# Counting nonzeros independently of the marks, moving a feature memset to the vector engine, and finishing the last row in two halves

A Trainium2 kernel in raw Bass, reviewed for correctness before it was run.

## The reference

~~~python
import numpy as np
import jax
import jax.numpy as jnp
def _softmax(x, axis=-1):
    return jax.nn.softmax(x, axis=axis)
def _gelu(x):
    return jax.nn.gelu(x, approximate=True)
def _silu(x):
    return jax.nn.silu(x)
def _sigmoid(x):
    return jax.nn.sigmoid(x)
def _layernorm(x, axis=-1, eps=1e-05):
    m = jnp.mean(x, axis=axis, keepdims=True)
    v = jnp.var(x, axis=axis, keepdims=True)
    return (x - m) / jnp.sqrt(v + eps)
def _scatter_add(tgt, idx, src, axis=0):
    return tgt.at[idx].add(src)
def _segment_sum(src, seg, n):
    return jax.ops.segment_sum(src, seg, n)
kernel_name = 'mk_adj_resnorm_d2_adj_r2_7e97f9'
def setup_inputs(seed: int=0):
    np.random.seed(seed)
    _w = jnp.asarray
    def _rec_inputs():
        import jax
        import jax.numpy as jnp
        _gk = jax.random.key(seed)
        x = -0.000929 + 1 * jax.random.normal(jax.random.fold_in(_gk, 1), (8192, 64), jnp.float32)
        _w = (1.0 + jnp.arange(8192, dtype=jnp.float32)) ** (-0.5)
        _w = _w / _w.mean()
        _pij = jnp.clip(0.000244141 * _w[:, None] * _w[None, :], 0.0, 1.0)
        _a = jax.random.uniform(jax.random.fold_in(_gk, 2), (8192, 8192)) < _pij
        _af = _a.astype(jnp.float32)
        adj = _af
        return (x, adj)
    x, adj = _rec_inputs()
    def _L0_gnn_setup():
        import jax, jax.numpy as jnp
        import numpy as np
        N, D_IN, D_OUT = (8192, 64, 64)
        AVG_DEG = 32.0
        L2_EPS = 1e-12
        key = jax.random.key(seed)
        kx, ka, kw, kb = jax.random.split(key, 4)
        X = jax.random.normal(kx, (N, D_IN), dtype=jnp.float32)
        adj = (jax.random.uniform(ka, (N, N)) < AVG_DEG / N).astype(jnp.float32)
        bound = 1.0 / np.sqrt(2 * D_IN)
        W = jax.random.uniform(kw, (2 * D_IN, D_OUT), dtype=jnp.float32, minval=-bound, maxval=bound)
        b = jax.random.uniform(kb, (D_OUT,), dtype=jnp.float32, minval=-bound, maxval=bound)
        return {'X': X, 'adj': adj, 'W': W, 'b': b}
    _L0_gnn_all = _L0_gnn_setup()
    _L0_gnn_in = {k: v for k, v in _L0_gnn_all.items() if k in ('W', 'b')}
    del _L0_gnn_all
    def _L1_gnn_setup():
        import jax, jax.numpy as jnp
        import numpy as np
        HOP = 2
        N = 8192
        HIDDEN = 64
        key = jax.random.key(seed)
        k1, k2, k3 = jax.random.split(key, 3)
        user_embs = jax.random.normal(k1, (N, HIDDEN), dtype=jnp.float32)
        adj = jax.random.uniform(k2, (N, N), dtype=jnp.float32)
        limit = float(np.sqrt(6.0 / (2 * HIDDEN + HIDDEN)))
        W = jax.random.uniform(k3, (HOP, 2 * HIDDEN, HIDDEN), dtype=jnp.float32, minval=-limit, maxval=limit)
        return {'user_embs': user_embs, 'adj': adj, 'W': W}
    _L1_gnn_all = _L1_gnn_setup()
    _L1_gnn_in = {k: v for k, v in _L1_gnn_all.items() if k in ('W',)}
    del _L1_gnn_all
    return {'x': x, 'adj': adj, 'L0_gnn_W': _L0_gnn_in['W'], 'L0_gnn_b': _L0_gnn_in['b'], 'L1_gnn_W': _L1_gnn_in['W']}
def reference(x, adj, L0_gnn_W, L0_gnn_b, L1_gnn_W):
    import jax
    import jax.numpy as jnp
    def _L0_gnn_ref(X, adj, W, b):
        import jax, jax.numpy as jnp
        import numpy as np
        N, D_IN, D_OUT = (8192, 64, 64)
        AVG_DEG = 32.0
        L2_EPS = 1e-12
        deg = jnp.clip(jnp.sum(adj, axis=1, keepdims=True) + 1.0, 1.0, None)
        h_neigh = (adj @ X + X) / deg
        concat = jnp.concatenate([X, h_neigh], axis=1)
        z = concat @ W + b
        out = jax.nn.relu(z)
        norm = jnp.linalg.norm(out, axis=1, keepdims=True)
        return out / jnp.maximum(norm, L2_EPS)
    def _L1_gnn_ref(user_embs, adj, W):
        import jax, jax.numpy as jnp
        import numpy as np
        HOP = 2
        N = 8192
        HIDDEN = 64
        x = user_embs
        for k in range(HOP):
            agg = adj @ x
            x = jnp.tanh(jnp.concatenate([agg, x], axis=1) @ W[k])
        return x
    x = _layernorm(x + _L0_gnn_ref(x, adj, L0_gnn_W, L0_gnn_b), axis=-1)
    x = _layernorm(x + _L1_gnn_ref(x, adj, L1_gnn_W), axis=-1)
    return x
_drawn_inputs = setup_inputs
def setup_inputs(seed=0):
    import zlib
    import numpy as np
    out = dict(_drawn_inputs(seed))
    spreads = {}
    factors = {}
    for name, (base, spread) in spreads.items():
        noise = np.random.default_rng([zlib.crc32(name.encode()), seed]).standard_normal(out[name].shape)
        drawn = base * np.exp(spread * noise) if base else spread * noise
        out[name] = jnp.asarray(drawn.astype(out[name].dtype))
    for name, factor in factors.items():
        out[name] = (out[name] * factor).astype(out[name].dtype)
    return out
~~~

## The kernel before

This version passed the check below.

Parts that the change does not touch are left out, as marked.

~~~python
from contextlib import ExitStack
import concourse.bass as bass
from concourse import mybir
ALU = mybir.AluOpType
ACT = mybir.ActivationFunctionType
AX = mybir.AxisListType
F32 = mybir.dt.float32
BF16 = mybir.dt.bfloat16
F8 = mybir.dt.float8e4
F32R = mybir.dt.float32r
U8 = mybir.dt.uint8
U32 = mybir.dt.uint32
P = 128
N = 8192
D = 64
BLK = 1024
NB = N // BLK
TB = BLK // P
HALF = BLK // 2
QH = TB // 2
NW = BLK // 16
STEPS = 2 * NB
ALL = STEPS * NB
XHI, XMID, XLO, YLO, YHI, YMID, PARTS = 0, 64, 128, 192, 256, 320, 384
GROUPS = 3
ORDERS = [[7, 6, 5, 4, 3, 2, 1, 0], [7, 6, 5, 4, 3, 2, 1, 0], [7, 6, 0, 5, 4, 3, 2, 1], [7, 6, 0, 5, 4, 1, 3, 2],
          [7, 0, 6, 1, 5, 2, 4, 3], [7, 0, 1, 6, 2, 3, 5, 4], [7, 0, 1, 2, 6, 3, 4, 5], [7, 0, 1, 2, 3, 4, 5, 6]]
ACC_ONE = {7: 2, 6: 1, 5: 0, 4: 1, 3: 0, 2: 1, 1: 0, 0: 1}
ACC_TWO = 2
LAST_ROWS = [7, 0, 6, 1, 5, 2, 4, 3]
ROWS = list(range(NB - 1, -1, -1)) + LAST_ROWS
def halves(row, col, one, two):
    return [(row, col, h, one, two) for h in range(2)]
def unit_order():
    units = []
    for row, col, one, two in [(6, 6, 1, 0), (5, 5, 1, 0), (7, 7, 1, 0), (6, 7, 1, 0), (5, 6, 1, 0), (5, 7, 1, 0),
                               (6, 7, 0, 1), (5, 7, 0, 1), (4, 4, 1, 0), (5, 6, 0, 1)]:
        units += halves(row, col, one, two)
    for row in range(4, -1, -1):
        if row < 4:
            units += halves(row, row, 1, 0)
        for col in range(NB - 1, row, -1):
            units += halves(row, col, 1, 1)
    for row in LAST_ROWS:
        for col in list(range(1, row + 1)) + [0]:
            units += halves(row, col, 0, 1)
    return units
UNITS = unit_order()
NU = len(UNITS)
THIRD = min(u for u, unit in enumerate(UNITS) if unit[4] and unit[1] <= unit[0])
AHEAD = 3
def sums_of(unit):
    row, col, h, one, two = unit
    sums = []
    if one:
        sums.append(("one", row))
    if two:
        sums.append(("two" if col > row else "low", row))
    return sums
OPENED, CLOSED = {}, {}
# ... lines 61 to 66 left out
SAVED = {}
# ... lines 68 to 73 left out
def saved_before(sum, h):
    least = 0
    for (other, half), count in SAVED.items():
        if half == h and acc_of(other) == acc_of(sum) and CLOSED[other, half] < OPENED[sum, h]:
            least = max(least, count)
    return least
def last_of(k):
    kind = "one" if k < NB else "low"
    return CLOSED[(kind, ROWS[k]), 1]
OWN_AFTER = [6, 9, 15] + [min(last_of(k) + 2, NU - 1) for k in range(3, 2 * NB)]
UPPER_AFTER = [None, 16, 21] + [last_of(k) + 2 for k in range(3, NB)]
TURN_AFTER = [3, 7, 11, 17] + [last_of(k) + (6 if k < NB else 3) for k in range(3, 2 * NB - 1)]
ADD_AFTER = []
for _k in range(2 * NB):
    _at = OWN_AFTER[_k] + 3
    if _k > NB:
        _at = max(_at, ADD_AFTER[-1] + 4)
    ADD_AFTER.append(_at)
MASK_Y_AFTER = {3: 9, 2: 16, 1: 22, 0: 34}
HIGH_PARTS = 0xFFFFF000
USES_1 = 1 + TB
EPI_END = USES_1 * (NB - 1) + 1 + TB // 2
TURN_STEP = 12
LN_EPS = 1e-5
L2_EPS = 1e-12
def gnn_kernel(nc, x, adj, w0, b0, w1, out):
    adj_t = adj.rearrange("(j q p) (i c) -> j i p q c", q=TB, p=P, c=BLK)
    out_t = out.rearrange("(j t p) d -> j p t d", t=TB, p=P)
    with ExitStack() as ctx:
        def sb(name, shape, dt):
            return ctx.enter_context(nc.sbuf_tensor(name, shape, dt))
        def psum(name, shape, dt):
            return ctx.enter_context(nc.psum_tensor(name, shape, dt))
        def sem(name):
            return ctx.enter_context(nc.semaphore(name))
# ... lines 109 to 129 left out
        x2_low = over("x2_low", feats_at[2], [P, 2, TB, P])
        def pair_of(high, mid, low, J):
            return high[:, J - 4] if J >= 4 else mid[:, J - 2] if J >= 2 else low[:, J]
        def y_pair(J):
            return pair_of(y_high, y_mid, y_low, J)
        def x2_pair(J):
            return pair_of(x2_high, x2_mid, x2_low, J)
        zpart = sb("zpart", [P, NB, TB * D], F32)
        agg = [sb(f"agg{g}", [P, BLK], F32) for g in range(GROUPS)]
        featT = sb("featT", [P, HALF], F32)
        src = sb("src", [P, TB * D], F32)
        z = sb("z", [P, TB * D], F32)
        twos = sb("twos", [P, 2, TB * 4, NW], U8)
        kept_y = twos[:, 0].rearrange("p a n -> p (a n)").bitcast(F32)
        sq = agg[0][:, 0:TB * D]
        rest = agg[1][:, 0:TB * D]
        nonzero = sb("nonzero", [P, NB * TB, NB], F32)
        result = nc.alloc_sbuf_tensor_at("result", [P, 2, TB * D], F32, offset=packed_at + 2 * TB * NW)
        y_sum = agg[2][:, 0:TB * D]
        y_kept = agg[2][:, TB * D:2 * TB * D]
        x2_kept = nonzero[:, :, :].rearrange("p t i -> p (t i)")
        x1_sum = src[:, :]
        sq_out = x2_kept
        def twos_of(u):
            if u < THIRD:
                return twos[:, u % 2]
# ... lines 156 to 263 left out
        def pass_wait(eng):
            eng.sem_inc(passed, 1)
        def tiles(ap):
            return ap.rearrange("p (t d) -> p t d", d=D)
        def spread(ap):
            return ap.unsqueeze(2).to_broadcast([P, TB, D])
        def part(J, col):
            return feats[col // P][:, bass.ds(J * TB, TB), col % P:col % P + D]
        def bytes_of(J, I, h):
            width = TB * NW
            return packed[:, bass.ds(((J * NB + I) * 2 + h) * width, width)]
        def words_of(J, I, h):
            width = TB * NW
            ap = packed[:, bass.ds(((J * NB + I) * 2 + h) * width, width)].bitcast(U32)
            return ap.rearrange("p (a n) -> p a n", a=TB)
        C1 = 6
        BITS = 1 + 2 * QH
        CONSTS = 4
        WEIGHTS = 16 * 18
        GC = [22, 5, 12]
        CHECK = 6
        NT = N // P
        CHUNKS = N // BLK
        g_base = [3, 3 + GC[0] * NT, 3 + (GC[0] + GC[1]) * NT]
        def unless_binary(eng):
            eng.wait_ge(checked, CHECK)
            return eng.value_load(wrong_int[:, :], min_val=0, max_val=1 << 24)
# ... lines 291 to 295 left out
        def _(sp):
# ... lines 297 to 305 left out
                (w_y_self[0:D, 0, :], w1[0, D:2 * D, :]), (w_y_self[D:P, 1, :], w1[0, D:2 * D, :]),
                (w_x2_self[0:D, 0, :], w1[1, D:2 * D, :]), (w_x2_self[D:P, 1, :], w1[1, D:2 * D, :]),
                (bias[:, :], b0.rearrange("(a d) -> a d", a=1).to_broadcast([P, D])),
            ]
            for J in range(NB):
                for k, I in enumerate(ORDERS[J]):
                    for u in range(4):
                        if J + k > 0:
                            sp.wait_ge(counted, 4 * (J * NB + k) + (u - 3))
                        sp.dma_start(raw[:, u, :].rearrange("p (q c) -> p q c", q=2),
                                     adj_t[J, I, :, 2 * u:2 * u + 2, :]).then_inc(raw_landed[u], 16)
                        if J == 0 and u == 1 and k < NB - 1:
                            load_x(sp, ORDERS[0][k + 1])
                        if J == 0 and u == 3 and k > 0:
                            if k == 1:
                                sp.wait_ge(zeroed, 2)
                            for dst, src_ap in weights[3 * (k - 1):3 * k]:
                                sp.dma_start(dst, src_ap).then_inc(weights_landed, 16)
            for m, J in enumerate(LAST_ROWS[:-1]):
                sp.wait_ge(out_ready, m + 1)
                sp.dma_start(out_t[J], tiles(result[:, m % 2])).then_inc(out_stored[m % 2], 16)
            for half in range(2):
                sp.wait_ge(out_ready, NB + half)
                t = slice(TB // 2 * half, TB // 2 * (half + 1))
                sp.dma_start(out_t[LAST_ROWS[-1]][:, t, :], tiles(result[:, 1])[:, t]).then_inc(out_stored[1], 16)
            for n in range(2):
                sp.wait_ge(out_stored[n], 16 * (NB // 2 + n))
            with sp.If(unless_binary(sp) > 0):
                sp.wait_ge(unit_done, NU)
                sp.sem_inc(stored, 16)
                sp.dma_start(features[0][:, :, 0:D], x.rearrange("(t p) d -> p t d", p=P)).then_inc(x_landed, 16)
                for L in range(3):
                    with sp.Fori(0, NT) as J:
                        m = J + L * NT
                        for c in range(CHUNKS):
                            sp.wait_ge(turned_chunk, m * CHUNKS + (c + 1))
                            pass_wait(sp)
                            sp.dma_start(raw[:, c % 2, 0:BLK], adj[bass.ds(J * P, P), c * BLK:(c + 1) * BLK]
                                         ).then_inc(chunk_landed[c % 2], 16)
                        if L == 2:
                            sp.wait_ge(steps, J * GC[2] + (g_base[2] + GC[2]))
                            pass_wait(sp)
                            sp.dma_start(out[bass.ds(J * P, P), :], z[:, 0:D]).then_inc(stored, 16)
                sp.wait_ge(stored, 16 * (NT + 1))
        @block.scalar
        def _(act):
            load_x(act, ORDERS[0][0])
            def count_step(J, s):
                k, h = divmod(s, 2)
                for u in (2 * h, 2 * h + 1):
                    act.wait_ge(marked, J * 4 * NB + (4 * k + u + 1))
                    for q in range(2):
                        words = raw[:, u, q * BLK:(q + 1) * BLK]
                        tile, I = J * TB + (2 * u + q), ORDERS[J][k]
                        ins = act.activation(words, words.bitcast(U32), ACT.Sign,
                                             accum_out=nonzero[:, tile:tile + 1, I])
                    ins.then_inc(counted, 1)
            def save_acc(J, h):
                act.wait_ge(product_done, J * STEPS + STEPS - 1 + h)
                if h == 0 and J > 0:
                    act.wait_ge(x1_ready, J)
                    act.wait_ge(epi_drained, USES_1 * J)
                for g in range(GROUPS):
                    ins = act.activation(agg[g][:, h * HALF:(h + 1) * HALF], acc[g][:, h, :], ACT.Copy, scale=0.5)
                ins.then_inc(acc_saved, 1)
            def save_own(J):
                act.wait_ge(epi_filled, USES_1 * J + 1)
# ... lines 373 to 380 left out
            def low_bits(u):
# ... lines 382 to 388 left out
                out_ap = wide[:, u % AHEAD].rearrange("p a (g b n) -> p (a g) b n", b=2, n=NW)[:, :, 0, :]
                act.activation(out_ap, twos_of(u).bitcast(F8), ACT.Abs).then_inc(low_ready, 1)
            def save_turned(k):
                act.wait_ge(turned, k + 1)
# ... lines 393 to 395 left out
            def save_sum(key):
                (kind, row), h = key
                act.wait_ge(unit_done, CLOSED[key] + 1)
                k = NB - 1 - row if kind != "low" else NB + LAST_ROWS.index(row)
                if kind == "one":
# ... lines 401 to 410 left out
                        act.wait_ge(upper_weighed, NB - 1)
                    else:
                        act.wait_ge(own_weighed, 2 * (NB if k == NB + 1 else k - 1))
                act.activation(target[:, h * HALF:(h + 1) * HALF], acc[acc_of((kind, row))][:, h, :], ACT.Copy,
                               scale=0.5).then_inc(sums_saved, 1)
            def take_tanh(k):
                ap = z[:, :] if k < NB else result[:, k % 2]
                act.wait_ge(own_read, k + 1)
                act.activation(ap, ap, ACT.Tanh).then_inc(tanh_done, 1)
            save_acc(NB - 1, 0)
            for u in range(NU + AHEAD + 8):
                if u < NU:
                    low_bits(u)
                if u == 1:
                    save_acc(NB - 1, 1)
                for k in range(2 * NB):
                    if TURN_AFTER[k] + 3 == u:
                        save_turned(k)
                for key in closed_at(u - 2):
                    save_sum(key)
                for k in range(2 * NB):
                    if ADD_AFTER[k] + 1 == u and k < 2 * NB - 1:
                        take_tanh(k)
            last = result[:, (2 * NB - 1) % 2]
            for half in range(2):
                act.wait_ge(own_read, 2 * NB + half)
                ap = last[:, 4 * half * D:4 * (half + 1) * D]
                act.activation(ap, ap, ACT.Tanh).then_inc(tanh_done, 1)
            with act.If(unless_binary(act) > 0):
                for L in (1, 2):
                    with act.Fori(0, NT) as J:
                        act.wait_ge(steps, J * GC[L] + (g_base[L] + 4))
                        act.activation(z[:, 0:D], z[:, 0:D], ACT.Tanh).then_inc(tanned, 1)
        @block.gpsimd
        def _(pool):
            pool.memset(w_a1[:, :], 0.0).then_inc(zeroed, 1)
            pool.memset(w_own[:, :], 0.0).then_inc(zeroed, 1)
            pool.memset(pow2[:, :, :], 0.0).then_inc(bits_ready, 1)
            for q in range(QH):
                for half in range(2):
                    pool.wait_ge(bits_ready, 1 + 2 * q + half)
                    pool.affine_select(out=pow2[:, q, :], in_=pow2[:, q, :], compare_op=ALU.not_equal,
                                       fill=float(2 ** (2 * q + half)) / 2, base=-half * NW,
                                       pattern=[[-1, NW]], channel_multiplier=1).then_inc(bits_ready, 1)
            def normal(n, cols=slice(0, TB)):
                pool.wait_ge(stat_ready, n)
                pool.tensor_scalar(stat[:, cols], stat[:, cols], L2_EPS ** 2, None, ALU.max).then_inc(pool_step, 1)
                pool.wait_ge(pool_step, n)
                pool.tensor_tensor(root[:, cols], stat[:, cols], minus_half[:, cols], ALU.pow).then_inc(root_ready, 1)
            def deviation(n, cols=slice(0, TB)):
                pool.wait_ge(stat_ready, n)
                pool.tensor_scalar(stat[:, cols], stat[:, cols], 1.0 / D, LN_EPS, ALU.mult, ALU.add).then_inc(pool_step, 1)
                pool.wait_ge(pool_step, n)
                pool.tensor_tensor(root[:, cols], stat[:, cols], minus_half[:, cols], ALU.pow).then_inc(root_ready, 1)
            pool.memset(feats[YHI // P][:, :, :], 0.0).then_inc(consts, 1)
            pool.memset(minus_half[:, :], -0.5).then_inc(consts, 1)
            pool.memset(ident[:, :], 0.0).then_inc(consts, 1)
            pool.wait_ge(consts, 3)
            pool.affine_select(out=ident[:, :], in_=ident[:, :], compare_op=ALU.not_equal, fill=1.0,
                               base=0, pattern=[[-1, P]], channel_multiplier=1).then_inc(consts, 1)
            for J in range(NB - 1):
                normal(2 * J + 1)
                deviation(2 * J + 2)
            for half in range(2):
                normal(2 * NB - 1 + half, slice(TB // 2 * half, TB // 2 * (half + 1)))
            for half in range(2):
                deviation(2 * NB + 1 + half, slice(TB // 2 * half, TB // 2 * (half + 1)))
            pool.wait_ge(product_done, ALL)
            def add_pair(into, pair, done):
                pool.tensor_tensor(tiles(into), pair[:, :, 0:2 * D:2], pair[:, :, 1:2 * D:2], ALU.add).then_inc(done, 1)
            def sum_x1(k):
                if k > NB:
                    pool.wait_ge(x1_used, k - NB)
                add_pair(x1_sum, y_pair(ROWS[k]), x1_sum_ready)
            pool.wait_ge(y_pair_ready, 7)
            pool.wait_ge(turned, 1)
            for k in range(NB, 2 * NB):
                sum_x1(k)
# ... lines 489 to 492 left out
            with pool.If(unless_binary(pool) > 0):
                def general_power(value):
                    pool.wait_ge(steps, value)
                    pool.tensor_tensor(root[:, 0:1], stat[:, 0:1], minus_half[:, 0:1], ALU.pow).then_inc(rooted, 1)
                with pool.Fori(0, NT) as J:
                    general_power(J * GC[0] + (g_base[0] + 12))
# ... lines 499 to 502 left out
        def _(pe):
            def pack(J, s):
                h = s % 2
                pe.wait_ge(marked, J * (2 * STEPS) + (2 * s + 2))
                if J + s > 0:
                    pe.wait_ge(pack_saved, J * STEPS + s)
# ... lines 509 to 523 left out
            def turn(J):
                pe.wait_ge(consts, CONSTS)
                pe.wait_ge(xin_landed[J], 16)
                if J > 0:
# ... lines 528 to 545 left out
            ONE = [(None, w_self, 0), (agg[2], w_y[:, :], 2 * D), (agg[0], w_a0[:, :], D), (agg[1], w_a1[:, :], D)]
# ... lines 547 to 550 left out
            def block_one(J):
                order = ORDERS[J]
                opening = order.index(0)
                for s in range(STEPS):
                    k, h = divmod(s, 2)
                    I = order[k]
                    if J * STEPS + s < ALL - 1:
                        pack(J, s + 1)
                    pe.wait_ge(planes_ready, J * STEPS + (s + 1))
                    if k == 0 and J > 0:
                        pe.wait_ge(acc_saved, J * 2 + (h - 1))
                    if J == 0:
                        if s == 0:
                            pe.wait_ge(lo_zeroed, 1)
                        pe.wait_ge(x_ready, k + 1)
                    groups = range(2)
                    if J == 0 and k == opening:
                        pe.wait_ge(consts, CONSTS)
                        groups = range(3)
                    elif I < J:
                        pe.wait_ge(x1_ready, I + 1)
                        groups = range(3)
                    multiply(I, h, groups, k == 0, opens=[2] if k == opening else []).then_inc(product_done, 1)
                    if J > 0 and s < TB:
                        weigh_tile(J - 1, s)
                    if s == TURN_STEP:
                        turn(J)
# ... lines 578 to 591 left out
            def turn_own(k):
                read = sum(1 for at in UPPER_AFTER if at is not None and at <= TURN_AFTER[k])
                if read:
                    pe.wait_ge(upper_read, read)
                if k == 0:
                    pe.wait_ge(epi_drained, EPI_END)
# ... lines 598 to 601 left out
                else:
                    J = ROWS[k]
# ... lines 604 to 607 left out
                    else:
                        pe.wait_ge(x2_ready, NB - J)
                    own = y_pair(J) if k < NB else x2_pair(J)
                    for pair in range(4):
                        for n in range(2):
                            mm = pe.matmul(ps_epi[:, pair * P:(pair + 1) * P],
                                           own[:, 2 * pair:2 * pair + 2, :].rearrange("p t c -> p (t c)")[:, n:4 * D:2], ident_r[:, :],
                                           start=n == 0, stop=n == 1, skip_group_check=True)
                mm.then_inc(turned, 1)
            def weigh_own(k):
                kind, w_of, w, sums = ("one", w_y_self, w_y_pair, agg[1]) if k < NB else ("low", w_x2_self, w_x2_pair, agg[k % 2])
                pe.wait_ge(turn_saved, k + 1)
                if k == 0:
                    pe.wait_ge(checked, 4)
                else:
                    pe.wait_ge(own_read, k)
                for half in range(2):
                    pe.wait_ge(sums_saved, SAVED[(kind, ROWS[k]), half])
                    for t in range(4):
                        tile = 4 * half + t
                        at = ps_pack[:, tile * D:(tile + 1) * D]
                        if k == 2 * NB - 1:
                            at = banks[1 - half][:, t * D:(t + 1) * D]
                        pe.matmul(at, featT[:, tile // 2 * P:(tile // 2 + 1) * P], w_of[:, tile % 2], start=True,
                                  stop=False, skip_group_check=True)
                        mm = pe.matmul(at, sums[:, tile * P:(tile + 1) * P], w[:, :], start=False, stop=True,
                                       skip_group_check=True)
                    mm.then_inc(own_weighed, 1)
            def weigh_upper(k):
                turns = sum(1 for at in TURN_AFTER if at < UPPER_AFTER[k])
                pe.wait_ge(turn_saved, turns)
                if k > 1:
                    pe.wait_ge(upper_read, k - 1)
                for half in range(2):
                    pe.wait_ge(sums_saved, SAVED[("two", ROWS[k]), half])
                for tile in range(TB):
                    mm = pe.matmul(ps_epi[:, tile * D:(tile + 1) * D], agg[0][:, tile * P:(tile + 1) * P], w_x2_pair[:, :],
                                   start=True, stop=True, skip_group_check=True)
                mm.then_inc(upper_weighed, 1)
            def multiply_unit(u):
                row, col, h, one, two = UNITS[u]
                pe.wait_ge(high_ready, u + 1)
                pe.wait_ge(low_ready, u + 1)
                for key in sums_of(UNITS[u]):
                    if key[0] == "one":
                        if col == 7:
                            pe.wait_ge(y7_step, 4)
                        else:
                            pe.wait_ge(y_pair_ready, 3 if col >= 4 else 7 - col)
                    else:
                        pe.wait_ge(x2_ready, NB - col)
                    begins = OPENED[key, h] == u
                    if begins:
# ... lines 661 to 676 left out
                if pair == 1:
                    multiply_unit(0)
            for u in range(NU):
                if u > 0:
                    multiply_unit(u)
                if u == 1:
                    check_sums()
                for k in range(2 * NB):
                    if OWN_AFTER[k] == u:
                        weigh_own(k)
                    if k < NB and UPPER_AFTER[k] == u:
                        weigh_upper(k)
                    if TURN_AFTER[k] == u:
                        turn_own(k)
            with pe.If(unless_binary(pe) > 0):
                pe.sem_inc(turned_chunk, 2)
                pe.sem_inc(added_chunk, 1)
                pe.wait_ge(x_landed, 16)
                for L in range(3):
# ... lines 696 to 732 left out
        def _(dve):
            def mark(J, s, pair):
                k, h = divmod(s, 2)
                u = 2 * h + pair
                dve.wait_ge(raw_landed[u], J * (16 * NB) + 16 * (k + 1))
                if J * STEPS + s > 1:
                    dve.wait_ge(pack_done, J * STEPS + (s - 1))
                out_ap = marks[:, h, 2 * pair:2 * pair + 2, :].rearrange("p q c -> p (q c)")
                dve.tensor_scalar(out_ap.bitcast(U8), raw[:, u, :], 1.0, 64.0, ALU.is_equal,
                                  ALU.mult).then_inc(marked, 1)
            def save_pack(J, s, I):
                dve.wait_ge(pack_done, J * STEPS + (s + 1))
                dve.tensor_scalar(bytes_of(J, I, s % 2), ps_pack[:, :], 1.0, None, ALU.mult, ALU.add,
                                  accum_out=packsum[:, bass.ds((J * NB + I) * 2 + s % 2, 1)]).then_inc(pack_saved, 1)
            def expand(J, I, h, used, wide=None):
# ... lines 748 to 752 left out
                for bit in range(8):
                    shift, op = (6 - bit, ALU.logical_shift_left) if bit < 7 else (1, ALU.logical_shift_right)
                    ins = dve.tensor_scalar(wide[:, :, bit * NW // 4:(bit + 1) * NW // 4], words, shift,
                                            0x40404040, op, ALU.bitwise_and)
                ins.then_inc(planes_ready, 1)
            def split_three(J, whole, col, low_col, n, done):
                hi, mid, low = (part(J, c) for c in (col, col + D, low_col))
# ... lines 760 to 766 left out
            def split_x(k):
                I = ORDERS[0][k]
# ... lines 769 to 792 left out
            def finish_one(J, n, half=None):
# ... lines 794 to 805 left out
                elif n == 3:
                    dve.wait_ge(root_ready, 2 * J + 1 + (half or 0))
                    dve.scalar_tensor_tensor(zt, zt, 0.0, wide_of(root[:, :]), ALU.max, ALU.mult).then_inc(signal, 1)
                elif n == 4:
# ... lines 810 to 833 left out
            FINISH = {8: (1, 2), 9: (3, 4), 10: (5, 6), 11: (7, 8), 12: (9,)}
            def split_y(J, first):
# ... lines 836 to 842 left out
                else:
                    dve.wait_ge(split, 3 * n + 2)
                    dve.tensor_copy(mid, tiles(rest)).then_inc(split, 1)
                    dve.wait_ge(split, 3 * n + 3)
                    dve.tensor_tensor(low, tiles(rest), mid, ALU.subtract).then_inc(x1_ready, 1)
            def block_one(J):
                order = ORDERS[J]
                for s in range(STEPS):
# ... lines 851 to 865 left out
                    if J > 0:
                        if s == 0:
                            degrees(J - 1)
                            keep_own(J - 1)
                        for m in FINISH.get(s, ()):
                            finish_one(J - 1, m)
                        if s in (12, 13):
                            split_y(J - 1, s == 12)
                        if s == 14 and J > 4:
                            keep_y(J - 1)
            dve.memset(feats[YLO // P][:, :, YLO % P:YLO % P + D], 0.0).then_inc(lo_zeroed, 1)
            for pair in range(2):
                mark(0, 0, pair)
            split_x(0)
            save_pack(0, 0, 7)
            dve.wait_ge(pack_saved, 1)
            expand(0, 7, 0, None)
            for pair in range(2):
                mark(0, 1, pair)
            block_one(0)
            dve.memset(ones[:, :], 1.0).then_inc(checked, 1)
            dve.tensor_reduce(worth[:, :], pow2[:, :, :], AX.X, ALU.add).then_inc(checked, 1)
            dve.wait_ge(consts, CONSTS)
            dve.tensor_copy(ident_r[:, :], ident[:, :]).then_inc(ident_ready, 1)
            dve.wait_ge(checked, 2)
            dve.tensor_scalar(worth[:, :], worth[:, :], -2.0, None, ALU.mult).then_inc(checked, 1)
            for J in range(1, NB):
                block_one(J)
            def two_bits(u):
                row, col, h = UNITS[u][:3]
                if u >= THIRD:
                    if h == 0:
                        two_bits_pair(u)
                    return
                if u >= 2:
                    dve.wait_ge(low_ready, u - 1)
                    dve.wait_ge(high_ready, u - 1)
                elif u == 0:
                    dve.wait_ge(y_pair_ready, 3)
                words = words_of(row, col, h)
                room = twos[:, u % 2].rearrange("p (a g) n -> p a (g n)", a=TB).bitcast(U32)
                for g in range(4):
                    ins = dve.tensor_scalar(room[:, :, g * NW // 4:(g + 1) * NW // 4], words, 6 - 2 * g, 0xC0C0C0C0,
                                            ALU.logical_shift_left, ALU.bitwise_and)
                ins.then_inc(twos_ready, 1)
            def two_bits_pair(u):
                row, col = UNITS[u][:2]
                if u > THIRD:
                    dve.wait_ge(low_ready, u - 2)
                    dve.wait_ge(high_ready, u - 2)
                width = TB * NW
                words = packed[:, (row * NB + col) * 2 * width:(row * NB + col + 1) * 2 * width].bitcast(U32).rearrange(
                    "p (a n) -> p a n", a=2 * TB)
                room = twos_pair(u)
                for g in range(4):
                    ins = dve.tensor_scalar(room[:, :, g * NW // 4:(g + 1) * NW // 4], words, 6 - 2 * g, 0xC0C0C0C0,
                                            ALU.logical_shift_left, ALU.bitwise_and)
                ins.then_inc(twos_ready, 2)
            def high_bits(u):
                dve.wait_ge(twos_ready, u + 1)
# ... lines 926 to 931 left out
                out_ap = wide[:, u % AHEAD].rearrange("p a (g b n) -> p (a g) b n", b=2, n=NW)[:, :, 1, :]
                dve.tensor_scalar(out_ap, twos_of(u), 128.0, 2.0, ALU.is_ge, ALU.mult).then_inc(high_ready, 1)
            def expand_unit(u):
                if u + 1 < NU:
# ... lines 936 to 974 left out
            def add_own(k):
                J = ROWS[k]
# ... lines 977 to 979 left out
                if k >= NB + 2:
                    dve.wait_ge(out_stored[k % 2], 16 * ((k - NB) // 2))
                if k >= NB:
                    dve.wait_ge(unit_done, OPENED[("low", LAST_ROWS[0]), 0])
                dve.wait_ge(own_weighed, 2 * k + 2)
                if k == NB:
                    dve.tensor_copy(into, ps_pack[:, :]).then_inc(own_read, 1)
                else:
                    if k > NB:
                        dve.wait_ge(upper_read, NB - 1 - J)
                    dve.tensor_tensor(into, ps_pack[:, :], zpart[:, J, :], ALU.add).then_inc(own_read, 1)
            def keep_upper(k):
                dve.wait_ge(upper_weighed, k)
                dve.wait_ge(own_read, k + 1)
                dve.tensor_copy(zpart[:, ROWS[k], :], ps_epi[:, :]).then_inc(upper_read, 1)
            def keep_x2(k):
                dve.wait_ge(tanh_done, k + 1)
                if k > 0:
                    dve.wait_ge(x2_ready, k)
# ... lines 999 to 1004 left out
            def keep_sum(J):
                n = 3 - J
                dve.tensor_tensor(tiles(y_sum), part(J, YHI), part(J, YMID), ALU.add).then_inc(y_step, 1)
                dve.wait_ge(y_step, 3 * n + 1)
                dve.tensor_tensor(tiles(y_sum), tiles(y_sum), part(J, YLO), ALU.add).then_inc(y_step, 1)
                dve.wait_ge(y_step, 3 * n + 2)
                dve.tensor_scalar(y_kept.bitcast(U32), y_sum.bitcast(U32), HIGH_PARTS, None,
# ... lines 1012 to 1016 left out
            def finish_row(k, n):
# ... lines 1018 to 1020 left out
                if n == 0:
                    dve.wait_ge(x1_sum_ready, k - NB + 1)
                    dve.wait_ge(tanh_done, k + 1)
                    ins = dve.tensor_tensor(r, r, x1_sum, ALU.add)
                elif n == 1:
# ... lines 1026 to 1030 left out
                    ins = dve.tensor_tensor(sq_out, r, r, ALU.mult)
                elif n == 4:
                    dve.tensor_reduce(stat[:, :], tiles(sq_out), AX.X, ALU.add).then_inc(stat_ready, 1)
                else:
                    dve.wait_ge(root_ready, k + 11)
                    dve.tensor_tensor(tiles(r), tiles(r), spread(root[:, :]), ALU.mult).then_inc(out_ready, 1)
                if n < 4:
                    ins.then_inc(normed, 1)
            LAST = 2 * NB - 1
            def finish_last(n, half):
                k, t = LAST, slice(4 * half, 4 * half + 4)
                cols = slice(4 * half * D, 4 * (half + 1) * D)
                r, signal = result[:, k % 2, cols], last_step[half]
                def wide_of(ap):
                    return ap[:, t].unsqueeze(2).to_broadcast([P, 4, D])
                if n == 0:
                    dve.wait_ge(own_weighed, 2 * k + 1 + half)
                    dve.tensor_tensor(r, banks[1 - half][:, 0:4 * D], zpart[:, ROWS[k], cols], ALU.add).then_inc(own_read, 1)
                elif n == 1:
                    dve.wait_ge(x1_sum_ready, NB)
                    dve.wait_ge(tanh_done, k + 1 + half)
                    dve.tensor_tensor(r, r, x1_sum[:, cols], ALU.add).then_inc(signal, 1)
                elif n == 2:
                    dve.wait_ge(signal, 1)
                    dve.tensor_reduce(mean[:, t], tiles(r), AX.X, ALU.add).then_inc(signal, 1)
                elif n == 3:
# ... lines 1057 to 1059 left out
                elif n == 4:
                    dve.wait_ge(signal, 3)
                    dve.tensor_tensor(sq_out[:, cols], r, r, ALU.mult).then_inc(signal, 1)
                elif n == 5:
                    dve.wait_ge(signal, 4)
                    dve.tensor_reduce(stat[:, t], tiles(sq_out[:, cols]), AX.X, ALU.add).then_inc(stat_ready, 1)
                else:
                    dve.wait_ge(root_ready, k + 11 + half)
# ... lines 1068 to 1090 left out
                    if k >= NB:
                        if ADD_AFTER[k] + 2 == u:
                            finish_row(k, 0)
                        if ADD_AFTER[k] + 3 == u:
                            finish_row(k, 2)
                        if ADD_AFTER[k] + 4 == u:
                            finish_row(k, 4)
                        if ADD_AFTER[k] + 5 == u:
                            finish_row(k, 5)
            dve.wait_ge(out_stored[LAST % 2], 16 * ((LAST - NB) // 2))
            dve.wait_ge(upper_read, NB - 1 - ROWS[LAST])
            for n in range(7):
                for half in range(2):
                    finish_last(n, half)
            with dve.If(unless_binary(dve) > 0):
                dve.wait_ge(unit_done, NU)
                for n in range(2):
                    dve.wait_ge(out_stored[n], 16 * (NB // 2 + n))
                dve.sem_inc(saved_chunk, 1)
                for L in range(3):
                    dve.memset(features[L][:, :, D:D + 1], 1.0).then_inc(steps, 1)
                class General:
                    def __init__(self, base):
                        self.base, self.count = base, 0
                    def step(self, ins):
                        ins.then_inc(steps, 1)
                        self.count += 1
                        dve.wait_ge(steps, self.base + self.count)
# ... lines 1119 to 1180 left out
def kernel(x, adj, L0_gnn_W, L0_gnn_b, L1_gnn_W):
# ... lines 1182 to 1187 left out
    ins = [nc.dram_tensor(name, a.shape, mybir.dt.from_np(a.dtype), kind="ExternalInput").ap()
           for name, a in arrays.items()]
    out = nc.dram_tensor("out", (N, D), F32, kind="ExternalOutput").ap()
# ... lines 1191 to 1193 left out
~~~

## The change

The change shortens the start, the first phase and the tail of the fused graph kernel. The scalar engine counts nonzero adjacency words as soon as a block lands, writing its Sign output to a scratch view of `twos` instead of back into `raw`. The vector engine clears only the part of the YHI/YMID features that is read before being written, replacing a full memset on the pool engine. The last row's units run all of half 0 before half 1, so weighing, tanh, layer norm and store of the first half overlap the products of the second.

~~~diff
--- before.py
+++ after.py
@@ -41,13 +41,18 @@
             units += halves(row, row, 1, 0)
         for col in range(NB - 1, row, -1):
             units += halves(row, col, 1, 1)
     for row in LAST_ROWS:
-        for col in list(range(1, row + 1)) + [0]:
-            units += halves(row, col, 0, 1)
+        cols = list(range(1, row + 1)) + [0]
+        if row == LAST_ROWS[-1]:
+            units += [(row, col, h, 0, 1) for h in range(2) for col in cols]
+        else:
+            for col in cols:
+                units += halves(row, col, 0, 1)
     return units
 UNITS = unit_order()
 NU = len(UNITS)
+LAST_UNITS = NU - 2 * (LAST_ROWS[-1] + 1)
 THIRD = min(u for u, unit in enumerate(UNITS) if unit[4] and unit[1] <= unit[0])
 AHEAD = 3
 def sums_of(unit):
     row, col, h, one, two = unit
@@ -79,8 +84,9 @@
     return least
 def last_of(k):
     kind = "one" if k < NB else "low"
     return CLOSED[(kind, ROWS[k]), 1]
+LAST_HALF = CLOSED[("low", LAST_ROWS[-1]), 0]
 OWN_AFTER = [6, 9, 15] + [min(last_of(k) + 2, NU - 1) for k in range(3, 2 * NB)]
 UPPER_AFTER = [None, 16, 21] + [last_of(k) + 2 for k in range(3, NB)]
 TURN_AFTER = [3, 7, 11, 17] + [last_of(k) + (6 if k < NB else 3) for k in range(3, 2 * NB - 1)]
 ADD_AFTER = []
@@ -139,8 +145,9 @@
         featT = sb("featT", [P, HALF], F32)
         src = sb("src", [P, TB * D], F32)
         z = sb("z", [P, TB * D], F32)
         twos = sb("twos", [P, 2, TB * 4, NW], U8)
+        signs = twos[:, 1].rearrange("p a n -> p (a n)").bitcast(BF16)
         kept_y = twos[:, 0].rearrange("p a n -> p (a n)").bitcast(F32)
         sq = agg[0][:, 0:TB * D]
         rest = agg[1][:, 0:TB * D]
         nonzero = sb("nonzero", [P, NB * TB, NB], F32)
@@ -277,9 +284,9 @@
             ap = packed[:, bass.ds(((J * NB + I) * 2 + h) * width, width)].bitcast(U32)
             return ap.rearrange("p (a n) -> p a n", a=TB)
         C1 = 6
         BITS = 1 + 2 * QH
-        CONSTS = 4
+        CONSTS = 3
         WEIGHTS = 16 * 18
         GC = [22, 5, 12]
         CHECK = 6
         NT = N // P
@@ -311,8 +318,9 @@
                 for k, I in enumerate(ORDERS[J]):
                     for u in range(4):
                         if J + k > 0:
                             sp.wait_ge(counted, 4 * (J * NB + k) + (u - 3))
+                            sp.wait_ge(marked, 4 * (J * NB + k) + (u - 3))
                         sp.dma_start(raw[:, u, :].rearrange("p (q c) -> p q c", q=2),
                                      adj_t[J, I, :, 2 * u:2 * u + 2, :]).then_inc(raw_landed[u], 16)
                         if J == 0 and u == 1 and k < NB - 1:
                             load_x(sp, ORDERS[0][k + 1])
@@ -352,13 +360,13 @@
             load_x(act, ORDERS[0][0])
             def count_step(J, s):
                 k, h = divmod(s, 2)
                 for u in (2 * h, 2 * h + 1):
-                    act.wait_ge(marked, J * 4 * NB + (4 * k + u + 1))
+                    act.wait_ge(raw_landed[u], J * (16 * NB) + 16 * (k + 1))
                     for q in range(2):
                         words = raw[:, u, q * BLK:(q + 1) * BLK]
                         tile, I = J * TB + (2 * u + q), ORDERS[J][k]
-                        ins = act.activation(words, words.bitcast(U32), ACT.Sign,
+                        ins = act.activation(signs, words.bitcast(U32), ACT.Sign,
                                              accum_out=nonzero[:, tile:tile + 1, I])
                     ins.then_inc(counted, 1)
             def save_acc(J, h):
                 act.wait_ge(product_done, J * STEPS + STEPS - 1 + h)
@@ -416,8 +424,12 @@
             def take_tanh(k):
                 ap = z[:, :] if k < NB else result[:, k % 2]
                 act.wait_ge(own_read, k + 1)
                 act.activation(ap, ap, ACT.Tanh).then_inc(tanh_done, 1)
+            def last_tanh(half):
+                act.wait_ge(own_read, 2 * NB + half)
+                ap = result[:, (2 * NB - 1) % 2, 4 * half * D:4 * (half + 1) * D]
+                act.activation(ap, ap, ACT.Tanh).then_inc(tanh_done, 1)
             save_acc(NB - 1, 0)
             for u in range(NU + AHEAD + 8):
                 if u < NU:
                     low_bits(u)
@@ -425,18 +437,16 @@
                     save_acc(NB - 1, 1)
                 for k in range(2 * NB):
                     if TURN_AFTER[k] + 3 == u:
                         save_turned(k)
+                if u == LAST_HALF + 4:
+                    last_tanh(0)
                 for key in closed_at(u - 2):
                     save_sum(key)
                 for k in range(2 * NB):
                     if ADD_AFTER[k] + 1 == u and k < 2 * NB - 1:
                         take_tanh(k)
-            last = result[:, (2 * NB - 1) % 2]
-            for half in range(2):
-                act.wait_ge(own_read, 2 * NB + half)
-                ap = last[:, 4 * half * D:4 * (half + 1) * D]
-                act.activation(ap, ap, ACT.Tanh).then_inc(tanh_done, 1)
+            last_tanh(1)
             with act.If(unless_binary(act) > 0):
                 for L in (1, 2):
                     with act.Fori(0, NT) as J:
                         act.wait_ge(steps, J * GC[L] + (g_base[L] + 4))
@@ -461,12 +471,11 @@
                 pool.wait_ge(stat_ready, n)
                 pool.tensor_scalar(stat[:, cols], stat[:, cols], 1.0 / D, LN_EPS, ALU.mult, ALU.add).then_inc(pool_step, 1)
                 pool.wait_ge(pool_step, n)
                 pool.tensor_tensor(root[:, cols], stat[:, cols], minus_half[:, cols], ALU.pow).then_inc(root_ready, 1)
-            pool.memset(feats[YHI // P][:, :, :], 0.0).then_inc(consts, 1)
             pool.memset(minus_half[:, :], -0.5).then_inc(consts, 1)
             pool.memset(ident[:, :], 0.0).then_inc(consts, 1)
-            pool.wait_ge(consts, 3)
+            pool.wait_ge(consts, 2)
             pool.affine_select(out=ident[:, :], in_=ident[:, :], compare_op=ALU.not_equal, fill=1.0,
                                base=0, pattern=[[-1, P]], channel_multiplier=1).then_inc(consts, 1)
             for J in range(NB - 1):
                 normal(2 * J + 1)
@@ -564,9 +573,9 @@
                             pe.wait_ge(lo_zeroed, 1)
                         pe.wait_ge(x_ready, k + 1)
                     groups = range(2)
                     if J == 0 and k == opening:
-                        pe.wait_ge(consts, CONSTS)
+                        pe.wait_ge(lo_zeroed, 2)
                         groups = range(3)
                     elif I < J:
                         pe.wait_ge(x1_ready, I + 1)
                         groups = range(3)
@@ -613,16 +622,16 @@
                             mm = pe.matmul(ps_epi[:, pair * P:(pair + 1) * P],
                                            own[:, 2 * pair:2 * pair + 2, :].rearrange("p t c -> p (t c)")[:, n:4 * D:2], ident_r[:, :],
                                            start=n == 0, stop=n == 1, skip_group_check=True)
                 mm.then_inc(turned, 1)
-            def weigh_own(k):
+            def weigh_own(k, part=range(2)):
                 kind, w_of, w, sums = ("one", w_y_self, w_y_pair, agg[1]) if k < NB else ("low", w_x2_self, w_x2_pair, agg[k % 2])
                 pe.wait_ge(turn_saved, k + 1)
                 if k == 0:
                     pe.wait_ge(checked, 4)
                 else:
                     pe.wait_ge(own_read, k)
-                for half in range(2):
+                for half in part:
                     pe.wait_ge(sums_saved, SAVED[(kind, ROWS[k]), half])
                     for t in range(4):
                         tile = 4 * half + t
                         at = ps_pack[:, tile * D:(tile + 1) * D]
@@ -682,9 +691,11 @@
                 if u == 1:
                     check_sums()
                 for k in range(2 * NB):
                     if OWN_AFTER[k] == u:
-                        weigh_own(k)
+                        weigh_own(k, range(2) if k < 2 * NB - 1 else [1])
+                    if k == 2 * NB - 1 and LAST_HALF + 2 == u:
+                        weigh_own(k, [0])
                     if k < NB and UPPER_AFTER[k] == u:
                         weigh_upper(k)
                     if TURN_AFTER[k] == u:
                         turn_own(k)
@@ -873,8 +884,9 @@
                             split_y(J - 1, s == 12)
                         if s == 14 and J > 4:
                             keep_y(J - 1)
             dve.memset(feats[YLO // P][:, :, YLO % P:YLO % P + D], 0.0).then_inc(lo_zeroed, 1)
+            dve.memset(feats[YHI // P][:, 0:TB, :], 0.0).then_inc(lo_zeroed, 1)
             for pair in range(2):
                 mark(0, 0, pair)
             split_x(0)
             save_pack(0, 0, 7)
@@ -892,19 +904,23 @@
             for J in range(1, NB):
                 block_one(J)
             def two_bits(u):
                 row, col, h = UNITS[u][:3]
-                if u >= THIRD:
+                if THIRD <= u and row != LAST_ROWS[-1] or THIRD <= u < LAST_UNITS and row == LAST_ROWS[-1]:
                     if h == 0:
                         two_bits_pair(u)
                     return
-                if u >= 2:
+                if u >= LAST_UNITS:
+                    if u % 2 == 0:
+                        dve.wait_ge(low_ready, u - 2)
+                        dve.wait_ge(high_ready, u - 2)
+                elif u >= 2:
                     dve.wait_ge(low_ready, u - 1)
                     dve.wait_ge(high_ready, u - 1)
                 elif u == 0:
                     dve.wait_ge(y_pair_ready, 3)
                 words = words_of(row, col, h)
-                room = twos[:, u % 2].rearrange("p (a g) n -> p a (g n)", a=TB).bitcast(U32)
+                room = twos_of(u).rearrange("p (a g) n -> p a (g n)", a=TB).bitcast(U32)
                 for g in range(4):
                     ins = dve.tensor_scalar(room[:, :, g * NW // 4:(g + 1) * NW // 4], words, 6 - 2 * g, 0xC0C0C0C0,
                                             ALU.logical_shift_left, ALU.bitwise_and)
                 ins.then_inc(twos_ready, 1)
@@ -1036,15 +1052,18 @@
                     dve.tensor_tensor(tiles(r), tiles(r), spread(root[:, :]), ALU.mult).then_inc(out_ready, 1)
                 if n < 4:
                     ins.then_inc(normed, 1)
             LAST = 2 * NB - 1
+            FIRST_LAST = LAST_HALF + 4
             def finish_last(n, half):
                 k, t = LAST, slice(4 * half, 4 * half + 4)
                 cols = slice(4 * half * D, 4 * (half + 1) * D)
                 r, signal = result[:, k % 2, cols], last_step[half]
                 def wide_of(ap):
                     return ap[:, t].unsqueeze(2).to_broadcast([P, 4, D])
                 if n == 0:
+                    dve.wait_ge(out_stored[k % 2], 16 * ((k - NB) // 2))
+                    dve.wait_ge(upper_read, NB - 1 - ROWS[k])
                     dve.wait_ge(own_weighed, 2 * k + 1 + half)
                     dve.tensor_tensor(r, banks[1 - half][:, 0:4 * D], zpart[:, ROWS[k], cols], ALU.add).then_inc(own_read, 1)
                 elif n == 1:
                     dve.wait_ge(x1_sum_ready, NB)
@@ -1096,13 +1115,14 @@
                         if ADD_AFTER[k] + 4 == u:
                             finish_row(k, 4)
                         if ADD_AFTER[k] + 5 == u:
                             finish_row(k, 5)
-            dve.wait_ge(out_stored[LAST % 2], 16 * ((LAST - NB) // 2))
-            dve.wait_ge(upper_read, NB - 1 - ROWS[LAST])
+                if 0 <= u - FIRST_LAST < 7:
+                    finish_last(u - FIRST_LAST, 0)
             for n in range(7):
-                for half in range(2):
-                    finish_last(n, half)
+                if n > NU + 9 - FIRST_LAST:
+                    finish_last(n, 0)
+                finish_last(n, 1)
             with dve.If(unless_binary(dve) > 0):
                 dve.wait_ge(unit_done, NU)
                 for n in range(2):
                     dve.wait_ge(out_stored[n], 16 * (NB // 2 + n))
~~~

## The check

The check is the build for the chip, then a run in the instruction-level simulator with its race detector on. The run must end, and the outputs must be finite and agree with the reference within bounds. The ways it can end:

A. it passes
B. a data race: two accesses to the same memory (SBUF, PSUM or DRAM) that nothing orders, a PSUM bank conflict among them
C. a semaphore race: a wait that different increments can meet, or an increment or clear that is not ordered with a wait and can change what the wait sees
D. deadlock or hang: instructions wait on each other for ever, whether the build finds the cycle, the simulator stops, or the run times out
E. NaN or inf turns up in an output or on the way
F. wrong values: finite, but they differ from the reference by more than the check allows
G. a read of memory that was never written or still holds another tile's data, or an access out of bounds
H. the build refuses the kernel: no space, an operand or instruction that the hardware rules do not allow, or a check of the builder such as low-precision accumulation
I. the chip stops the program with an error

## The review, before the run

**Unit numbering.** THIRD = 78, NU = 150 and LAST_UNITS = 142. Row 3 half 0 is units 142–145 and half 1 is 146–149, so LAST_HALF = 145. OPENED, CLOSED and SAVED are derived from UNITS, so they follow the new order.

**`twos` slots in the last units.** An even u waits for `low_ready` and `high_ready` at u-2, so units up to u-3 are done. That covers the slots of u-4 and u-3. The odd unit is covered by the wait before it. `twos_ready` is 142 on entry and then rises by 1 per unit, matching `twos_ready, u + 1`. This assumes the hidden part of `twos_of` indexes by u % 2 and not by h.

**First half of the last row.**
- PE runs `turn_own(15)` at 144 and `weigh_own(15, [0])` at 147.
- ACT's `save_turned(15)` and `save_sum(low 3, half 0)` both fall at 147, after `low_bits(147)`.
- `own_weighed` reaches 31, which `finish_last(0, 0)` awaits at 149. `own_read` becomes 16 and ACT's `last_tanh(0)` at 149 makes `tanh_done` 16.
- `save_sum` for half 1 is at ACT 151, after that tanh, and nothing the tanh waits for needs that `save_sum`. No cycle.

**Overlap with `finish_row(14)`** (steps at 148–151).
- `stat_ready` 25 is issued at 150, before `finish_last(1, 0)` waits for `x1_sum_ready` 8. Pool can proceed.
- The `root_ready` 25 wait at 151 precedes the new writes of `mean`, `sq_out` and `stat`.
- `stat_ready` 26 and 27, `root_ready` 26 and 27, and `out_ready` 7, 8, 9 stay in order.
- The seven half-0 steps end at u = 155, inside a loop that the `NU + 9` test implies runs to 159.

**PSUM.** ACT reads acc half 0 while PE writes half 1, which is another 2 KiB bank. `banks[1]` is rewritten only after `turn_saved` 16 and `own_read` 15. Half 1 uses the other bank.

**`raw` reuse.** ACT no longer waits for `marked`, but SP now waits for both `counted` and `marked` at n-3. Both readers of a slot are therefore done before its next DMA. ACT's `raw_landed` threshold equals the vector engine's, and no later DMA on that semaphore can start early.

**Memset.** Group 2 is read unwritten only at J = 0, I = 0, which is exactly `feats[2][:, 0:TB]`. PE waits `lo_zeroed, 2`. Later reads have I < J and wait for `x1_ready`. CONSTS = 3 matches the three remaining pool increments, and `consts, 2` covers `ident` and `minus_half`.

**Numerics.** Sign of a U32 word is 0 or 1, exact in bf16. `signs` holds 2048 bytes = 1024 bf16 = BLK.

**Least trusted: `signs = twos[:, 1]`.** There are two questions.
- Every count activation overwrites the same scratch, with no wait between consecutive ACT writes. One in-order engine should land them in order and nobody reads the bytes. Still, the kernel guards its own engine's reuse elsewhere (`dve.wait_ge(high_ready, u - 1)`, `dve.wait_ge(own_read, k + 1)`), so a strict detector could object.
- The vector engine writes `twos[:, 1]` in `two_bits(1)`, which has no wait of its own. It needs an earlier wait that covers the last `counted`. `degrees(NB - 1)` must wait for the counts, but its position relative to `expand_unit(0)` is not shown. `kept_y` uses only `twos[:, 0]`, so it does not clash.

**Smaller doubt.** `finish_last(0, 1)` repeats the wait on `out_stored[1]` ≥ 48 while the half-0 store may be adding to that semaphore. The value was already observed at `finish_last(0, 0)`, so no other increment can satisfy it falsely.

The two-half schedule and the memset hold in the shown code, given the assumptions noted above. The scratch alias is the only serious threat, and it probably holds through in-order writes and the degree wait.

A 0.48, B 0.37, C 0.04, D 0.04, E 0.01, F 0.03, G 0.02, H 0.01, I 0.00

Forecast: A

## The result

The version failed with a data race.

~~~text
RaceCondition: Single-core race (core 0)
WRITE(twos) without proper synchronization with prior op WRITE(twos) which is Activation instruction #2, but this WRITE is only synchronized with Activation instructions through #0.
Prior Instruction I-1150 : ACT Activation wait:S[raw_landed0]>=16 out=[dt.bfloat16@twos_set+1024:[[2048, 128], [1, 1024]], dt.float32@nonzero_set+7:[[512, 128], [8, 1]]] in=[dt.uint32@raw_set:[[8192, 128], [1, 1024]], 0, 1, 0] func=ActivationFunctionType.Sign 
Current Instruction I-1151 : ACT Activation out=[dt.bfloat16@twos_set+1024:[[2048, 128], [1, 1024]], dt.float32@nonzero_set+15:[[512, 128], [8, 1]]] in=[dt.uint32@raw_set+1024:[[8192, 128], [1, 1024]], 0, 1, 0] func=ActivationFunctionType.Sign  update:S[counted]++1
~~~

## The repair

A later version passed the same check. Against the failing version:

~~~diff
--- before.py
+++ after.py
@@ -140,21 +140,20 @@
             return pair_of(y_high, y_mid, y_low, J)
         def x2_pair(J):
             return pair_of(x2_high, x2_mid, x2_low, J)
         zpart = sb("zpart", [P, NB, TB * D], F32)
         agg = [sb(f"agg{g}", [P, BLK], F32) for g in range(GROUPS)]
         featT = sb("featT", [P, HALF], F32)
         src = sb("src", [P, TB * D], F32)
         z = sb("z", [P, TB * D], F32)
         twos = sb("twos", [P, 2, TB * 4, NW], U8)
-        signs = twos[:, 1].rearrange("p a n -> p (a n)").bitcast(BF16)
-        kept_y = twos[:, 0].rearrange("p a n -> p (a n)").bitcast(F32)
-        sq = agg[0][:, 0:TB * D]
+        signs = twos[:, :, :, :].rearrange("p h a n -> p h (a n)")
+        sq = kept_y = agg[0][:, 0:TB * D]
         rest = agg[1][:, 0:TB * D]
         nonzero = sb("nonzero", [P, NB * TB, NB], F32)
         result = nc.alloc_sbuf_tensor_at("result", [P, 2, TB * D], F32, offset=packed_at + 2 * TB * NW)
         y_sum = agg[2][:, 0:TB * D]
         y_kept = agg[2][:, TB * D:2 * TB * D]
         x2_kept = nonzero[:, :, :].rearrange("p t i -> p (t i)")
         x1_sum = src[:, :]
         sq_out = x2_kept
         def twos_of(u):
@@ -356,28 +355,33 @@
                             sp.dma_start(out[bass.ds(J * P, P), :], z[:, 0:D]).then_inc(stored, 16)
                 sp.wait_ge(stored, 16 * (NT + 1))
         @block.scalar
         def _(act):
             load_x(act, ORDERS[0][0])
             def count_step(J, s):
                 k, h = divmod(s, 2)
                 for u in (2 * h, 2 * h + 1):
                     act.wait_ge(raw_landed[u], J * (16 * NB) + 16 * (k + 1))
+                    slot = 4 * (J * NB + k) + u
+                    if slot > 1:
+                        act.wait_ge(counted, slot - 1)
                     for q in range(2):
                         words = raw[:, u, q * BLK:(q + 1) * BLK]
                         tile, I = J * TB + (2 * u + q), ORDERS[J][k]
-                        ins = act.activation(signs, words.bitcast(U32), ACT.Sign,
+                        ins = act.activation(signs[:, u % 2, q * BLK:(q + 1) * BLK], words.bitcast(U32), ACT.Sign,
                                              accum_out=nonzero[:, tile:tile + 1, I])
                     ins.then_inc(counted, 1)
             def save_acc(J, h):
                 act.wait_ge(product_done, J * STEPS + STEPS - 1 + h)
                 if h == 0 and J > 0:
                     act.wait_ge(x1_ready, J)
+                    if J > 4:
+                        act.wait_ge(y_pair_ready, J - 4)
                     act.wait_ge(epi_drained, USES_1 * J)
                 for g in range(GROUPS):
                     ins = act.activation(agg[g][:, h * HALF:(h + 1) * HALF], acc[g][:, h, :], ACT.Copy, scale=0.5)
                 ins.then_inc(acc_saved, 1)
             def save_own(J):
                 act.wait_ge(epi_filled, USES_1 * J + 1)
                 act.activation(featT[:, :], ps_epi[:, :], ACT.Copy).then_inc(epi_drained, 1)
             for J in range(NB):
                 for s in range(STEPS):
~~~

## Which parts matter

Each of these was run through the same check:

- only the part of the repair at lines 149 to 151 (from `signs = twos[:, 1].rearrange("p a n -> p (a n)").bitcast(BF16)`) of the failing version: was refused by the build ("AssertionError: activation free size mismatch: AP[0] has 4096 elements per partition, AP[1] has 1024 elements per partition /   line 1210, in kernel: gnn_kernel(nc, *ins, out) /   line 357, in gnn_kernel: @block.scalar")
- only the part of the repair at lines 368 to 368 (from `ins = act.activation(signs, words.bitcast(U32), ACT.Sign,`) of the failing version: was refused by the build ("IndexError: too many indices for AP: access pattern is 2-dimensional, but 3 were indexed /   line 1211, in kernel: gnn_kernel(nc, *ins, out) /   line 358, in gnn_kernel: @block.scalar")
- the repair without its part at lines 149 to 151 (from `signs = twos[:, 1].rearrange("p a n -> p (a n)").bitcast(BF16)`) of the failing version: was refused by the build ("IndexError: too many indices for AP: access pattern is 2-dimensional, but 3 were indexed /   line 1216, in kernel: gnn_kernel(nc, *ins, out) /   line 358, in gnn_kernel: @block.scalar")
- the repair without its part at lines 368 to 368 (from `ins = act.activation(signs, words.bitcast(U32), ACT.Sign,`) of the failing version: was refused by the build ("AssertionError: activation free size mismatch: AP[0] has 4096 elements per partition, AP[1] has 1024 elements per partition /   line 1215, in kernel: gnn_kernel(nc, *ins, out) /   line 357, in gnn_kernel: @block.scalar")
- the repair without its part at lines 375 to 375 (from `act.wait_ge(epi_drained, USES_1 * J)`) of the failing version: failed with a data race ("RaceCondition: Single-core race (core 0) / WRITE(agg0) without proper synchronization with prior op READ(agg0) which is DVE instruction #1304, but this WRITE is only synchronized with DVE instructions through #1290. / Prior Instruction I-16920 : DVE TensorTensor out=[dt.float32r@y_high_set+1:[[4096, 128], [2, 512]]] in=[dt.float32@z_set:[[512, 128], [1, 512]], dt.float32@agg0_set:[[1024, 128], [1, 512]]] op=AluOpType.subtract  update:S[y_pair_ready]++1")
- only the part of the repair at lines 365 to 365 (from `for q in range(2):`) of the failing version: failed with a data race, as before

## Why

**The fault.** The change gives every count activation the same output bytes. The scratch is `signs = twos[:, 1].rearrange("p a n -> p (a n)").bitcast(BF16)`, which is 2048 bytes, or 1024 bf16 elements. One activation over BLK = 1024 words fills it completely. `count_step` issues `act.activation(signs, words.bitcast(U32), ACT.Sign,` twice per `u`, for q = 0 and q = 1. Only `ins.then_inc(counted, 1)` after the inner loop signals anything, and ACT waits on nothing between the two.

**The message, counted out.** `nonzero` has rows of NB = 8, so offset 7 is tile 0, I = 7, and offset 15 is tile 1, I = 7. Since `ORDERS[0][0]` is 7, these are J = 0, k = 0, u = 0, with q = 0 and then q = 1. I-1150 writes `twos_set+1024` after `raw_landed0>=16`. I-1151 writes the same 1024 elements with no wait at all. The checker therefore credits ACT as synchronised with itself only through #0, while the earlier write is #2.

Before the change the output was `words`, a different part of `raw` for each `u` and `q`. A second write to the same part came only after SP had waited on `counted`, reloaded the slot, and the marks had been made.

**What removes it.** Three parts work together.
- The new `signs` view covers all 4096 bytes of `twos` as bytes. The output `signs[:, u % 2, q * BLK:(q + 1) * BLK]` gives four separate slots of 1024 bytes, so q = 0 and q = 1 no longer overlap.
- Slots return every second `u`. `act.wait_ge(counted, slot - 1)` means that counts 0 to slot-2 are finished, which includes the last user of the same slot.
- The view now includes `twos[:, 0]`, where `kept_y` lived, so `kept_y` moves to `agg[0]`. That creates a new hazard. `save_acc` with h = 0 writes `agg[0][:, 0:512]`, exactly those bytes. Its wait on `x1_ready` is met by `split_y` at s = 13, while `keep_y` runs at s = 14. `act.wait_ge(y_pair_ready, J - 4)` closes this.

**What the runs decide.**
- The `counted` wait alone races as before, because it places nothing between q = 0 and q = 1.
- The view and the indexed output cannot be tried separately. Either one without the other is refused at build, by a 4096 against 1024 size mismatch or by an IndexError.
- The repair without the `y_pair_ready` wait races on `agg0`. The prior read subtracts `agg0` from `z` into `y_high`.
- The repair without the `counted` wait was not run. By the shown code, with the body of ACT's step loop left out, it should race at u = 2, which would overwrite the slot of u = 0 with only `raw_landed[2]` before it.

**Cure or silence.** For the Sign outputs the repair orders or separates writes that no shown line reads, so it satisfies the checker rather than saving a value. The `y_pair_ready` wait protects live data, but only from a reuse that the repair itself introduced.

**Not involved.** The split of the last row, the new memset with `CONSTS = 3`, the extra `marked` wait in SP, and the earlier tanh and weighing are all unchanged in the version that passed.

**Not settled.** Any lines that order the last Sign writes before the vector engine fills `twos` are left out. The pass of the repaired version shows only that the checker found no race there.

## On a chip

Probably no harm: both writes put dead Sign values into scratch that no shown line reads, and the counts go to separate `nonzero` columns, so their landing order changes no result. This rests on the code; the Trainium skill's page "VectorE: DVE Perf Modes" shows that program order on one engine does not make a read after a write safe, but no shown read depends on these bytes. No chip run is shown.

## The review in hindsight

The review found the exact place and named the cause, then chose A at 0.48 over B at 0.37. It wrote that "Every count activation overwrites the same scratch, with no wait between consecutive ACT writes", which is what the tool reports. The step that went wrong is the next sentence: "One in-order engine should land them in order and nobody reads the bytes."

That assumes issue order counts as synchronisation and that dead values are exempt. The check runs a race detector, which compares accesses and waits and does not ask whether a value is used.

The code already waits on an engine's own semaphores between dependent instructions, in these cases where the second reads what the first wrote. `pool.wait_ge(consts, 3)`, changed here to 2, stands between the pool engine's own memset of `ident` and its own `affine_select` on it. `pool.wait_ge(pool_step, n)` does the same for `stat`. The vector engine waits on its own `split` between dependent steps. In the `for g in range(4)` loop of `two_bits` same-engine instructions go unsignalled, but they write disjoint columns. The count loop had this property while it wrote `words`, and lost it with `signs`.

No run shown contradicts the rest of the review. The unit numbers, the two-half schedule, the memset and the `raw` reuse all survive unchanged in the version that passed.

## What to carry to other kernels

When an output is redirected from per-trip storage to one shared scratch, compare the addresses of consecutive writes even if they come from one engine and nobody reads them. On the scalar, vector or pool engine, check that a semaphore wait or an explicit drain stands between such overlapping writes or, with separate slots, before each slot is used again; a wait once per outer trip does not order two writes inside that trip. When the scratch grows to make room for slots, follow the evicted buffer to its new home and check every writer there; here the moved `kept_y` raced on `agg0` without its own wait.
